# A change to a kernel

A Trainium2 kernel in Tile for eight cores. Each change is traced through the code before it is run; then its result is given, and at the end why.

## The inputs

From the reference program:

~~~python
kernel_name = 'mk_xattn_seq_d2_seqx_r8_d16588'
~~~

The reference program's inputs, by name, type and shape, before any split over the cores:

~~~text
x: bfloat16 [8, 100, 128]
ctx_1024: bfloat16 [8, 1444, 128]
L0_xattn_wq: bfloat16 [128, 1024]
L0_xattn_wk: bfloat16 [128, 1024]
L0_xattn_wv: bfloat16 [128, 1024]
L0_xattn_wo: bfloat16 [1024, 128]
L0_xattn_norm_w: bfloat16 [128]
~~~

## The kernel

This version passes the check below.

~~~python
from concourse import bass, mybir
from concourse.masks import make_identity
BF = mybir.dt.bfloat16
F32 = mybir.dt.float32
ALU = mybir.AluOpType
ACT = mybir.ActivationFunctionType
AX = mybir.AxisListType
ET = mybir.EngineType
NQ, D, NH = 100, 128, 16
NKV = 1444
NT = 12
KT = [122, 122] + [120] * 10
OFF = [sum(KT[:t]) for t in range(NT)]
KW = [128 if t % 4 < 3 and t != 1 or t == NT - 1 else KT[t] for t in range(NT)]
HEADS = [0, 2, 1, 3, *range(4, NH, 2), *range(5, NH, 2)]
GROUPS = [(0, 4), (4, 4), (8, 4), (12, 3)]
LAST = len(GROUPS) - 1
BLOCKS = [(0, 4), (4, 8), (8, 10), (10, 12)]
SHIFT2 = 30.0
def input_shard_spec():
    b = ("core_a", "core_b", "hbm")
    return {
        "x": (b, None, None), "ctx_1024": (b, None, None), "L0_xattn_wv": (None, b), "L0_xattn_wo": (b, None),
    }
def kernel(tc, ins, outs):
    with tc.manual_schedule(engines={ET.PE, ET.Activation, ET.DVE, ET.SP, ET.Pool}):
        body(tc, ins, outs)
def body(tc, ins, outs):
    nc = tc.nc
    x, ctx = ins["x"], ins["ctx_1024"]
    wq, wk, wv, wo = (ins["L0_xattn_" + k] for k in ("wq", "wk", "wv", "wo"))
    nw = ins["L0_xattn_norm_w"]
    out = outs[0]
    v, s, g, pe, sy = nc.vector, nc.scalar, nc.gpsimd, nc.tensor, nc.sync
    with tc.sbuf_pool(name="sb", bufs=1) as sb, tc.sbuf_pool(name="pp", bufs=20) as pp, tc.sbuf_pool(
        name="pl", bufs=2
    ) as pl, tc.psum_pool(name="ps", bufs=4) as ps, tc.psum_pool(name="pc", bufs=2) as pc, tc.psum_pool(
        name="pm", bufs=2
    ) as pm:
        x_sb = sb.tile([NQ, D], BF, name="x_sb")
        nw_sb = sb.tile([D, 1], BF, name="nw_sb")
        wq_sb = sb.tile([D, 256], BF, name="wq_sb")
        wk_sb = sb.tile([D, 256], BF, name="wk_sb")
        wq_my = sb.tile([D, 128], BF, name="wq_my")
        wk_my = sb.tile([D, 128], BF, name="wk_my")
        wv_sb = sb.tile([D, 128], BF, name="wv_sb")
        wo_sb = sb.tile([128, D], BF, name="wo_sb")
        cn = sb.tile([122, NT, D], BF, name="cn")
        ca = sb.tile([122, NT, 132], BF, name="ca")
        c_main = ctx[0, 0:1440, :].rearrange("(p t) d -> p t d", t=NT)
        c_rest = ctx[0, 1440:1444, :].rearrange("(p t) d -> p t d", t=2)
        sy.dma_start(out=x_sb[:], in_=x[0, :, :])
        g.dma_start(out=nw_sb[:], in_=nw[:].unsqueeze(1))
        sy.dma_start(out=wk_sb[:], in_=wk[:, 0:256])
        sy.dma_start(out=wq_sb[:], in_=wq[:, 0:256])
        sy.dma_start(out=cn[0:120, 0:4, :], in_=c_main[:, 0:4, :])
        sy.dma_start(out=cn[120:122, 0:2, :], in_=c_rest)
        sy.dma_start(out=cn[0:120, 4:NT, :], in_=c_main[:, 4:NT, :])
        pid = sy.partition_id()
        sy.dma_start(out=wq_my[:], in_=wq[:, bass.ds(pid * 128, 128)])
        sy.dma_start(out=wk_my[:], in_=wk[:, bass.ds(pid * 128, 128)])
        sy.dma_start(out=wv_sb[:], in_=wv[:, :])
        sy.dma_start(out=wo_sb[:], in_=wo[:, :])
        ones = sb.tile([128, 128], BF, name="ones")
        v.memset(ones[:], 1.0)
        ident = sb.tile([128, 128], BF, name="ident")
        make_identity(nc, ident[:])
        eps = sb.tile([128, 1], F32, name="eps")
        v.memset(eps[:], 1e-6)
        tiny = sb.tile([128, 2], F32, name="tiny")
        s.preload_act_table_set("natural_log_exp_and_others")
        qT = sb.tile([128, 2, NQ], BF, name="qT")
        cT = sb.tile([D, NKV + 8], BF, name="cT")
        v.memset(cT[:, NKV : NKV + 8], 0.0)
        v.memset(ca[:, :, D : D + 1], 1.0)
        rl_all = sb.tile([128, 17], F32, name="rl_all")
        v.memset(rl_all[:], 1.0)
        mine = sb.tile([NQ, D], BF, name="mine")
        identf = sb.tile([128, 128], F32, name="identf")
        g.tensor_copy(identf[:], ident[:])
        def warm(n, w=128):
            d = pc.tile([128, 512], F32, name="c")
            for _ in range(n):
                pe.matmul(d[:, 0:w], lhsT=ones[:, 0:128], rhs=ones[:, 0:w], start=True, stop=True)
        def warm2(n):
            d = pc.tile([128, 512], F32, name="c")
            for _ in range(n):
                pe.matmul(d[:, 0:128], lhsT=ones[:, 0:128], rhs=ones[:, 0:128], start=True, stop=True)
        wqT = sb.tile([128, 2, D], BF, name="wqT")
        wvT = sb.tile([128, 2, D], BF, name="wvT")
        g.memset(wqT[:], 0.0)
        g.memset(wvT[:], 0.0)
        wkT = sb.tile([128, 2, D], BF, name="wkT")
        wkT_my = sb.tile([128, D], BF, name="wkT_my")
        ma_my = sb.tile([128, D], BF, name="ma_my")
        ma = sb.tile([128, 8, D], BF, name="ma")
        mx_my = sb.tile([128, 3 * D], BF, name="mx_my")
        mx = sb.tile([128, 8, 3 * D], BF, name="mx")
        def share(dst, src):
            with tc.collective(replica_groups=[list(range(8))], shared_outs=[dst[:]], sems=1) as cc:
                (recv,) = cc.sems
                cc.remote_dma_broadcast_einops(dst[:], src[:], remote_sem=recv, repeat="R p f -> S p R f")
                cc.wait_inc(recv, 16, acquire=[dst[:]])
        def transpose(pool, tag, src, evacs, k=128):
            t_ps = pool.tile([128, 1024], BF, name=tag)
            pe.transpose(t_ps[:, 0:k], src, ident[0:k, 0:k])
            for f in evacs:
                f(t_ps)
        xsq = sb.tile([NQ, D], F32, name="xsq")
        st = sb.tile([NQ, 4], F32, name="st")
        dg = sb.tile([NQ, 2, NQ], BF, name="dg")
        rb = sb.tile([128, 1, NQ], F32, name="rb")
        xT = sb.tile([D, NQ], BF, name="xT")
        xnT = sb.tile([D, NQ], BF, name="xnT")
        qk = sb.tile([D, NH * NQ], BF, name="qk")
        ctp = {}
        def ctx_evac(b, eng):
            o, w = OFF[b * 4], sum(KT[b * 4 : b * 4 + 4])
            eng(cT[:, o : o + w], ctp[b][:, 0:w])
        def ctx_transpose(b, eng):
            t_ps = pm.tile([128, 1024], BF, name="m")
            o = OFF[b * 4]
            for t in range(b * 4, b * 4 + 4):
                k = KT[t]
                pe.transpose(t_ps[:, OFF[t] - o : OFF[t] - o + k], cn[0:k, t, :], ident[0:k, 0:k])
            ctp[b] = t_ps
            if eng:
                ctx_evac(b, eng)
        qkp = {}
        def qk_evac(p0, n):
            m = n * NQ // 2 if p0 < 8 else 0
            if m:
                v.tensor_copy(qk[:, p0 * NQ : p0 * NQ + m], qkp[p0][:, 0:m])
            s.copy(qk[:, p0 * NQ + m : (p0 + n) * NQ], qkp[p0][:, m : n * NQ])
        def qk_proj(p0, n):
            qkp[p0] = k_ps = pm.tile([128, 512], F32, name="m")
            for p in range(p0, p0 + n):
                h = HEADS[p]
                w = mx[:, h // 2, 0:D] if h % 2 else ma[:, h // 2, :]
                pe.matmul(k_ps[:, (p - p0) * NQ : (p - p0 + 1) * NQ], lhsT=w, rhs=xnT[:], start=True, stop=True)
        vcopy, scopy = v.tensor_copy, s.copy
        warm(16)
        transpose(pm, "m", x_sb[:], [lambda p: v.tensor_scalar(xT[:], p[:, 0:NQ], nw_sb[:], None, op0=ALU.mult)], NQ)
        s.activation(xsq[:], x_sb[:], ACT.Square, accum_out=st[:, 0:1])
        s.activation(st[:, 1:2], st[:, 0:1], ACT.Ln, bias=eps[0:NQ], scale=1.0 / D)
        s.activation(st[:, 2:3], st[:, 1:2], ACT.Exp, scale=-0.5)
        v.tensor_scalar(dg[:, 0, :], ident[0:NQ, 0:NQ], st[:, 2:3], None, op0=ALU.mult)
        v.scalar_tensor_tensor(
            dg[:, 1, :], ident[0:NQ, 0:NQ], st[:, 2:3], dg[:, 0, :], op0=ALU.mult, op1=ALU.subtract
        )
        warm(3)
        t_ps = pm.tile([128, 1024], BF, name="m")
        for j in range(2):
            pe.transpose(t_ps[:, j * D : (j + 1) * D], wk_sb[:, j * D : (j + 1) * D], ident[:])
        s.copy(wkT[:], t_ps[:, 0 : 2 * D].rearrange("p (j d) -> p j d", j=2))
        warm(2)
        q_ps = ps.tile([128, 512], F32, name="s")
        for j in range(2):
            pe.matmul(
                q_ps[:, j * NQ : (j + 1) * NQ], lhsT=wq_sb[:, j * D : (j + 1) * D], rhs=xT[:], start=True, stop=True
            )
        s.copy(qT[:], q_ps[:, 0 : 2 * NQ].rearrange("p (j q) -> p j q", j=2))
        warm(1)
        r_ps = ps.tile([128, 512], F32, name="s")
        pe.matmul(r_ps[:, 0:NQ], lhsT=ones[0:NQ, :], rhs=dg[:, 0, :], start=True, stop=False)
        c_ps = pm.tile([128, 1024], BF, name="m")
        def c_part(t0, eng):
            for t in (t0, t0 + 1):
                pe.transpose(c_ps[:, OFF[t] : OFF[t] + KT[t]], cn[0 : KT[t], t, :], ident[0 : KT[t], 0 : KT[t]])
            o, w = OFF[t0], KT[t0] + KT[t0 + 1]
            eng(cT[:, o : o + w], c_ps[:, o : o + w])
        warm(2)
        pe.matmul(r_ps[:, 0:NQ], lhsT=ones[0:NQ, :], rhs=dg[:, 1, :], start=False, stop=True)
        v.tensor_copy(rb[:, 0, :], r_ps[:, 0:NQ])
        k_ps = [ps.tile([128, 512], F32, name="s"), pc.tile([128, 512], F32, name="c")]
        for j in range(2):
            for a in range(2):
                h = slice(a * 64, a * 64 + 64)
                pe.matmul(k_ps[a][:, j * NQ : (j + 1) * NQ], lhsT=wkT[h, j, :], rhs=qT[h, j, :], start=True, stop=True)
        c_part(0, scopy)
        for j in range(2):
            v.tensor_tensor(
                qk[:, j * 200 : (j + 1) * 200].rearrange("p (t q) -> p t q", t=2),
                k_ps[j][:, 0:200].rearrange("p (t q) -> p t q", t=2), rb[:].to_broadcast([128, 2, NQ]), op=ALU.mult,
            )
        g.tensor_tensor(xnT[:], xT[:], rb[:, 0, :], op=ALU.mult)
        warm(3)
        def pair(lhsT, rhs):
            o_ps = pm.tile([128, 512], F32, name="m")
            for a in range(2):
                pe.matmul(o_ps[:, a * D : (a + 1) * D], lhsT=lhsT[:, a, :], rhs=rhs[:], start=True, stop=True)
            return o_ps
        def by_head(dst):
            return [
                lambda p: v.tensor_copy(dst[0:64, 0, :], p[0:64, 0:128]),
                lambda p: v.tensor_copy(dst[64:128, 1, :], p[64:128, 0:128]),
            ]
        def m_a():
            transpose(pc, "c", wq_my[:], by_head(wqT))
        def m_b():
            transpose(pc, "c", wk_my[:], [lambda p: v.tensor_copy(wkT_my[:], p[:, 0:128])])
        def m_c():
            o_ps = pair(wqT, wkT_my)
            v.tensor_copy(ma_my[:], o_ps[:, 0:D])
            share(ma, ma_my)
            v.tensor_copy(mx_my[:, 0:D], o_ps[:, D : 2 * D])
        sy.dma_start(out=ca[0:120, :, 0:D], in_=c_main)
        sy.dma_start(out=ca[120:122, 0:2, 0:D], in_=c_rest)
        def wvo_a():
            transpose(pm, "m", wv_sb[:], by_head(wvT))
        def wvo_b():
            o_ps = pair(wvT, wo_sb)
            v.tensor_copy(mx_my[:, D : 3 * D], o_ps[:, 0 : 2 * D])
            share(mx, mx_my)
        def wvo(p):
            h = HEADS[p]
            return mx[:, h // 2, (1 + h % 2) * D : (2 + h % 2) * D]
        CT = sb.tile([D, NH * NQ], BF, name="CT")
        xa = sb.tile([NQ, D], F32, name="xa")
        steps = [(gi, t) for gi in range(len(GROUPS)) for t in range(NT)]
        acc, pts, lss, aps = {}, {}, {}, {}
        def score_first():
            w, k = KW[0], KT[0]
            pts[0] = pt = pp.tile([128, 400], BF, name="pt")
            for a in (0, 200):
                sp = ps.tile([128, 512], F32, name="s")
                pe.matmul(sp[0:w, 0:200], lhsT=cT[:, 0:w], rhs=qk[:, a : a + 200], start=True, stop=True)
                s.activation(pt[0:k, a : a + 200], sp[0:k, 0:200], ACT.Exp)
        def score(i):
            if i == 0:
                return score_first()
            gi, t = steps[i]
            q0, n, k = GROUPS[gi][0] * NQ, GROUPS[gi][1] * NQ, KT[t]
            sp = ps.tile([128, 512], F32, name="s")
            w = KW[t]
            pe.matmul(sp[0:w, 0:n], lhsT=cT[:, OFF[t] : OFF[t] + w], rhs=qk[:, q0 : q0 + n], start=True, stop=True)
            pt = pp.tile([128, 400], BF, name="pt")
            s.activation(pt[0:k, 0:n], sp[0:k, 0:n], ACT.Exp)
            pts[i] = pt
        def add(i):
            gi, t = steps[i]
            n, k = GROUPS[gi][1] * NQ, KT[t]
            eng = v if t % 3 or gi == LAST and t == 9 else g
            if t < 3:
                lss[gi, t] = pts[i]
            else:
                ls = lss[gi, t % 3]
                eng.tensor_tensor(ls[0:k, 0:n], ls[0:k, 0:n], pts[i][0:k, 0:n], op=ALU.add)
        def merge(gi, j):
            n, k = GROUPS[gi][1] * NQ, KT[j]
            a, b = lss[gi, 1], lss[gi, j]
            v.tensor_tensor(a[0:k, 0:n], a[0:k, 0:n], b[0:k, 0:n], op=ALU.add)
        def pv(i):
            gi, t = steps[i]
            n, k = GROUPS[gi][1] * NQ, KT[t]
            if t == 0:
                acc[gi] = pc.tile([128, 512], F32, name="c")
            pe.matmul(
                acc[gi][:, 0:n], lhsT=cn[0:k, t, :], rhs=pts[i][0:k, 0:n], start=(t == 0), stop=(t == NT - 1)
            )
        def evac(gi):
            p0, nh = GROUPS[gi]
            v.tensor_copy(CT[:, p0 * NQ : (p0 + nh) * NQ], acc[gi][:, 0 : nh * NQ])
        def l_mm(l_ps, src, k, nh, first, last):
            n = nh * NQ
            for h in range(nh):
                w = min(128, n - h * NQ)
                pe.matmul(
                    l_ps[0:w, h : h + 1], lhsT=src[0:k, h * NQ : h * NQ + w], rhs=ones[0:k, 0:1],
                    start=(first and h == 0), stop=last, skip_group_check=True,
                )
        def sums(gi):
            aps[gi, "l"] = l_ps = pm.tile([128, 512], F32, name="m")
            l_mm(l_ps, lss[gi, 1], 122, GROUPS[gi][1], True, True)
        def recip(gi):
            p0, nh = GROUPS[gi]
            v.reciprocal(rl_all[0:NQ, p0 : p0 + nh], aps[gi, "l"][0:NQ, 0:nh])
        def a_mm(gi, h0, h1):
            p0 = GROUPS[gi][0]
            aps[gi, h0] = pm.tile([128, 512], F32, name="m")
            for h in range(h0, h1):
                pe.matmul(
                    aps[gi, h0][0:NQ, (h - h0) * D : (h - h0 + 1) * D], lhsT=CT[:, (p0 + h) * NQ : (p0 + h + 1) * NQ],
                    rhs=wvo(p0 + h), start=True, stop=True,
                )
        def a_add(gi, h0, h):
            p = GROUPS[gi][0] + h
            v.scalar_tensor_tensor(
                xa[:], aps[gi, h0][0:NQ, (h - h0) * D : (h - h0 + 1) * D], rl_all[0:NQ, p : p + 1], xa[:] if p else x_sb[:],
                op0=ALU.mult, op1=ALU.add,
            )
        LAG = 3
        todo = {
            0: [lambda: c_part(2, vcopy)],
            1: [m_a, lambda: ctx_transpose(1, vcopy)],
            2: [m_b],
            3: [m_c],
            5: [lambda: ctx_transpose(2, vcopy)],
            6: [wvo_a],
            7: [wvo_b],
        }
        for gi in range(1, len(GROUPS)):
            e = gi * NT - (5 if gi > 1 else 4)
            qg = (GROUPS[gi][0], 4)
            todo.setdefault(e, []).append(lambda qg=qg: qk_proj(*qg))
            todo.setdefault(e + 1, []).append(lambda qg=qg: qk_evac(*qg))
        def later(i, f, *a):
            todo.setdefault(i, []).append(lambda: f(*a))
        for gi in range(LAST):
            e = (gi + 1) * NT
            a = e + 6
            later(e + 1, merge, gi, 2)
            later(e + 2, merge, gi, 0)
            for d, f in ((e + 3, evac), (e + 5, sums), (e + 6, recip)):
                later(d, f, gi)
            nh = GROUPS[gi][1]
            for h0, h1 in ((0, 3), (3, nh)) if nh > 4 else ((0, nh),):
                later(a, a_mm, gi, h0, h1)
                for h in range(h0, h1):
                    later(a + 1 + h - h0, a_add, gi, h0, h)
                a += 6
        n_steps = len(steps)
        first_adds = {i: [] for i in range(8)}
        first_adds.update({8: range(0, 5), 9: (5, 6), 10: (7, 8, 9), 11: (10,), 12: (11,)})
        for i in range(n_steps):
            score(i)
            for j in first_adds.get(i, [i - 1]):
                add(j)
            if i >= LAG:
                pv(i - LAG)
            for f in todo.get(i, []):
                f()
        p_last = sb.tile([122, NT * NQ], BF, name="p_last")
        lq = slice((NH - 1) * NQ, NH * NQ)
        def score_last(b):
            t0, t1 = BLOCKS[b]
            sp = ps.tile([128, 512], F32, name="s")
            for t in range(t0, t1):
                pe.matmul(
                    sp[:, (t - t0) * NQ : (t - t0 + 1) * NQ], lhsT=cT[:, OFF[t] : OFF[t] + 128], rhs=qk[:, lq],
                    start=True, stop=True,
                )
            s.activation(p_last[:, t0 * NQ : t1 * NQ], sp[0:122, 0 : (t1 - t0) * NQ], ACT.Exp)
        def pv_last(b):
            for t in range(*BLOCKS[b]):
                k = KT[t]
                pe.matmul(
                    acc_last[:, 0:NQ], lhsT=cn[0:k, t, :], rhs=p_last[0:k, t * NQ : (t + 1) * NQ],
                    start=(t == 0), stop=(t == NT - 1),
                )
        def l_last_mm(b):
            for t in range(*BLOCKS[b]):
                k, w = KT[t], min(128, (NT - t) * NQ)
                pe.matmul(
                    l_last[0:w, 0:1], lhsT=p_last[0:k, t * NQ : t * NQ + w], rhs=ones[0:k, 0:1],
                    start=(t == 0), stop=(t == NT - 1),
                )
        p0, nh = GROUPS[LAST]
        score_last(0)
        add(n_steps - 1)
        pv(n_steps - 3)
        score_last(1)
        pv(n_steps - 2)
        score_last(2)
        pv(n_steps - 1)
        score_last(3)
        merge(LAST, 2)
        merge(LAST, 0)
        acc_last = pc.tile([128, 512], F32, name="c")
        l_last = ps.tile([128, 512], F32, name="s")
        for b in range(len(BLOCKS)):
            pv_last(b)
            if b < 2:
                l_last_mm(b)
        l_last_mm(2)
        l_last_mm(3)
        s.copy(CT[:, lq], acc_last[:, 0:NQ])
        evac(LAST)
        sums(LAST)
        a_mm(LAST, 0, nh)
        recip(LAST)
        v.reciprocal(rl_all[0:NQ, NH - 1 : NH], l_last[0:NQ, 0:1])
        a_sb = sb.tile([NQ, nh + 1, D], BF, name="a_sb")
        for h in range(nh):
            src, rl = aps[LAST, 0][0:NQ, h * D : (h + 1) * D], rl_all[0:NQ, p0 + h : p0 + h + 1]
            v.tensor_scalar(a_sb[:, h, :], src, rl, None, op0=ALU.mult)
        xp_ps = pm.tile([128, 512], F32, name="m")
        pe.matmul(xp_ps[:, 0:NQ], lhsT=xa[:], rhs=identf[0:NQ, 0:NQ], start=True, stop=False)
        a_last = ps.tile([128, 512], F32, name="s")
        pe.matmul(a_last[0:NQ, 0:D], lhsT=CT[:, lq], rhs=wvo(NH - 1), start=True, stop=True)
        s.mul(a_sb[:, nh, :], a_last[0:NQ, 0:D], rl_all[0:NQ, NH - 1 : NH])
        warm2(3)
        for h in range(nh):
            pe.matmul(xp_ps[:, 0:NQ], lhsT=a_sb[:, h, :], rhs=ident[0:NQ, 0:NQ], start=False, stop=False)
        pe.matmul(xp_ps[:, 0:NQ], lhsT=a_sb[:, nh, :], rhs=ident[0:NQ, 0:NQ], start=False, stop=True)
        warm2(4)
        xpT = sb.tile([D, NQ], BF, name="xpT")
        s.copy(xpT[:], xp_ps[:, 0:NQ])
        blocks = [(0, 2), (2, 6), (6, 10), (10, 12)]
        s2 = [ps.tile([128, 512], F32, name="s") for _ in blocks]
        for sp, (t0, t1) in zip(s2, blocks):
            for t in range(t0, t1):
                pe.matmul(
                    sp[:, (t - t0) * NQ : (t - t0 + 1) * NQ], lhsT=cT[:, OFF[t] : OFF[t] + 128], rhs=xpT[:],
                    start=True, stop=True,
                )
        for h in range(nh):
            a_add(LAST, 0, h)
        v.scalar_tensor_tensor(
            xa[:], a_last[0:NQ, 0:D], rl_all[0:NQ, NH - 1 : NH], xa[:], op0=ALU.mult, op1=ALU.add
        )
        p2 = sb.tile([122, NT, NQ], BF, name="p2")
        for sp, (t0, t1) in zip(s2, blocks):
            s.activation(
                p2[:, t0:t1, :], sp[0:122, 0 : (t1 - t0) * NQ].rearrange("p (t q) -> p t q", q=NQ), ACT.Exp,
                bias=-SHIFT2,
            )
        c2 = pc.tile([128, 512], F32, name="c")
        for t in range(NT):
            k = KT[t]
            pe.matmul(c2[0:NQ, 0:129], lhsT=p2[0:k, t, :], rhs=ca[0:k, t, 0:129], start=(t == 0), stop=(t == NT - 1))
        rl2 = rl_all[0:NQ, NH : NH + 1]
        v.reciprocal(rl2, c2[0:NQ, 128:129])
        v.scalar_tensor_tensor(mine[:], c2[0:NQ, 0:D], rl2, xa[:], op0=ALU.mult, op1=ALU.add)
        okt = sb.tile([128, 2, NH + 1], F32, name="okt")
        cnt = sb.tile([128, 1], BF, name="cnt")
        fl = sb.tile([1, 1], F32, name="fl")
        v.tensor_scalar(okt[:, 0, :], rl_all[:], 1e-30, None, op0=ALU.is_gt)
        v.scalar_tensor_tensor(
            okt[:, 1, :], rl_all[:], 1e26, okt[:, 0, :], op0=ALU.is_lt, op1=ALU.mult, accum_out=cnt[:]
        )
        f_ps = pm.tile([128, 512], F32, name="m")
        pe.matmul(f_ps[0:1, 0:1], lhsT=cnt[:], rhs=ones[:, 0:1], start=True, stop=True)
        v.tensor_scalar(fl[:], f_ps[0:1, 0:1], 128.0 * (NH + 1) - 0.5, None, op0=ALU.is_gt)
        H = NQ // 2
        every = sb.tile([H, 8, 2 * D], BF, name="every")
        fe = sb.tile([1, 8, 1], F32, name="fe")
        ov = out[:, :, :].rearrange("r (p t) d -> p r (t d)", t=2)
        parts = [(0, 26), (26, H)]
        with tc.collective(replica_groups=[list(range(8))], shared_outs=[every[:], fe[:]], sems=3) as cc:
            for (a, b), sem in zip(parts, cc.sems):
                cc.remote_dma_broadcast_einops(
                    every[a:b], mine[2 * a : 2 * b, :], remote_sem=sem, repeat="R (p t) f -> S p R (t f)", sizes={"t": 2}
                )
            cc.remote_dma_broadcast_einops(fe[:], fl[:], remote_sem=cc.sems[2], repeat="R p f -> S p R f")
            for (a, b), sem in zip(parts, cc.sems):
                cc.wait_inc(sem, 16, acquire=[every[a:b]])
            cc.wait_inc(cc.sems[2], 16, acquire=[fe[:]])
        for a, b in parts:
            sy.dma_start(out=ov[a:b], in_=every[a:b])
        fs = sb.tile([1, 1], F32, name="fs")
        fi = sb.tile([1, 1], mybir.dt.int32, name="fi")
        v.tensor_reduce(fs[:], fe[:, :, 0], axis=AX.X, op=ALU.add)
        v.tensor_scalar(fi[:], fs[:], 7.5, None, op0=ALU.is_lt)
        bad = nc.values_load(fi[0:1, 0:1], min_val=0, max_val=1)
        def row_softmax(lhs, m, dst):
            sp = [ps.tile([128, 512], F32, name="s") for _ in range(3)]
            w = [sum(KT[b * 4 : b * 4 + 4]) for b in range(3)]
            mx = fbp.tile([128, 8], F32, name="mx")
            p = fbp.tile([128, NKV], BF, name="p")
            pT = fbp.tile([122, NT, 128], BF, name="pT")
            for b in range(3):
                o = OFF[b * 4]
                pe.matmul(sp[b][0:m, 0 : w[b]], lhsT=lhs, rhs=cT[:, o : o + w[b]], start=True, stop=True)
                v.tensor_reduce(mx[0:m, b : b + 1], sp[b][0:m, 0 : w[b]], axis=AX.X, op=ALU.max)
            v.tensor_reduce(mx[0:m, 3:4], mx[0:m, 0:3], axis=AX.X, op=ALU.max)
            v.tensor_scalar(mx[0:m, 3:4], mx[0:m, 3:4], -1.0, None, op0=ALU.mult)
            for b in range(3):
                o = OFF[b * 4]
                s.activation(
                    p[0:m, o : o + w[b]], sp[b][0:m, 0 : w[b]], ACT.Exp, bias=mx[0:m, 3:4],
                    accum_out=mx[0:m, 4 + b : 5 + b],
                )
            v.tensor_reduce(mx[0:m, 7:8], mx[0:m, 4:7], axis=AX.X, op=ALU.add)
            v.reciprocal(mx[0:m, 7:8], mx[0:m, 7:8])
            for b in range(3):
                tp = pm.tile([128, 1024], BF, name="m")
                for t in range(b * 4, b * 4 + 4):
                    o = (t % 4) * 128
                    pe.transpose(tp[0 : KT[t], o : o + m], p[0:m, OFF[t] : OFF[t] + KT[t]], ident[0:m, 0:m])
                for t in range(b * 4, b * 4 + 4):
                    o = (t % 4) * 128
                    v.tensor_copy(pT[0 : KT[t], t, 0:m], tp[0 : KT[t], o : o + m])
            c = pc.tile([128, 512], F32, name="c")
            for t in range(NT):
                k = KT[t]
                pe.matmul(c[0:m, 0:D], lhsT=pT[0:k, t, 0:m], rhs=cn[0:k, t, :], start=(t == 0), stop=(t == NT - 1))
            v.tensor_scalar(dst, c[0:m, 0:D], mx[0:m, 7:8], None, op0=ALU.mult)
        with tc.If(bad != 0):
            with tc.sbuf_pool(name="fb", bufs=2) as fbp:
                with tc.For_i(0, NH * NQ, NQ) as q0:
                    lq = fbp.tile([D, NQ], BF, name="lq")
                    v.tensor_copy(lq[:], qk[:, bass.ds(q0, NQ)])
                    cf = fbp.tile([NQ, D], BF, name="cf")
                    row_softmax(lq[:], NQ, cf[:])
                    tp = pm.tile([128, 1024], BF, name="m")
                    pe.transpose(tp[:, 0:NQ], cf[:], ident[0:NQ, 0:NQ])
                    v.tensor_copy(CT[:, bass.ds(q0, NQ)], tp[:, 0:NQ])
                aT2 = ps.tile([128, 512], F32, name="s")
                a2 = ps.tile([128, 512], F32, name="s")
                for p in range(NH):
                    cq = CT[:, p * NQ : (p + 1) * NQ]
                    pe.matmul(aT2[:, 0:NQ], lhsT=wvo(p), rhs=cq, start=(p == 0), stop=False)
                    pe.matmul(a2[0:NQ, 0:D], lhsT=cq, rhs=wvo(p), start=(p == 0), stop=(p == NH - 1))
                pe.matmul(aT2[:, 0:NQ], lhsT=x_sb[:], rhs=ident[0:NQ, 0:NQ], start=False, stop=True)
                xpT2 = fbp.tile([D, NQ], BF, name="xpT2")
                v.tensor_copy(xpT2[:], aT2[:, 0:NQ])
                xa2 = fbp.tile([NQ, D], F32, name="xa2")
                v.tensor_tensor(xa2[:], a2[0:NQ, 0:D], x_sb[:], op=ALU.add)
                c2f = fbp.tile([NQ, D], F32, name="c2f")
                row_softmax(xpT2[:], NQ, c2f[:])
                fin = fbp.tile([128, D], BF, name="fin")
                v.memset(fin[:], 0.0)
                v.tensor_tensor(fin[0:NQ, :], c2f[:], xa2[:], op=ALU.add)
                ev2 = fbp.tile([128, 8, D], BF, name="ev2")
                with tc.collective(replica_groups=[list(range(8))], shared_outs=[ev2[:]], sems=1) as cc:
                    (recv,) = cc.sems
                    cc.remote_dma_broadcast_einops(ev2[:], fin[:], remote_sem=recv, repeat="R p f -> S p R f")
                    cc.wait_inc(recv, 16, acquire=[ev2[:]])
                sy.dma_start(out=out[:, :, :].rearrange("r q d -> q r d"), in_=ev2[0:NQ, :, :])
~~~

## The check

Each version is built for the chip and then run in the instruction-level simulator with its race detector on. The run must end, and the outputs must be finite and agree with the reference within bounds. A version can fail by a data race, a semaphore race, a deadlock, NaN or inf, wrong values, a read of memory that it has not written, or a refusal by the build. The simulator fills memory that was never written with NaN and refuses most reads of bytes that still belong to an earlier tile. Tile gives a tile its slot at its first write; tiles of one tag take their slots in the order in which the code first writes them, while other ready work may be reordered; a deadlock over slots is found when the kernel is built.

## Change 1, to the kernel above

~~~diff
--- before.py
+++ after.py
@@ -164,20 +164,24 @@
         r_ps = ps.tile([128, 512], F32, name="s")
         pe.matmul(r_ps[:, 0:NQ], lhsT=ones[0:NQ, :], rhs=dg[:, 0, :], start=True, stop=False)
         c_ps = pm.tile([128, 1024], BF, name="m")
-        def c_part(t0, eng):
+        def c_evac(t0, eng):
+            o, w = OFF[t0], KT[t0] + KT[t0 + 1]
+            eng(cT[:, o : o + w], c_ps[:, o : o + w])
+        def c_part(t0, eng=None):
             for t in (t0, t0 + 1):
                 pe.transpose(c_ps[:, OFF[t] : OFF[t] + KT[t]], cn[0 : KT[t], t, :], ident[0 : KT[t], 0 : KT[t]])
-            o, w = OFF[t0], KT[t0] + KT[t0 + 1]
-            eng(cT[:, o : o + w], c_ps[:, o : o + w])
-        warm(2)
+            if eng:
+                c_evac(t0, eng)
+        c_part(0)
+        warm(0)
         pe.matmul(r_ps[:, 0:NQ], lhsT=ones[0:NQ, :], rhs=dg[:, 1, :], start=False, stop=True)
-        v.tensor_copy(rb[:, 0, :], r_ps[:, 0:NQ])
+        s.copy(rb[:, 0, :], r_ps[:, 0:NQ])
+        c_evac(0, scopy)
         k_ps = [ps.tile([128, 512], F32, name="s"), pc.tile([128, 512], F32, name="c")]
         for j in range(2):
             for a in range(2):
                 h = slice(a * 64, a * 64 + 64)
                 pe.matmul(k_ps[a][:, j * NQ : (j + 1) * NQ], lhsT=wkT[h, j, :], rhs=qT[h, j, :], start=True, stop=True)
-        c_part(0, scopy)
         for j in range(2):
             v.tensor_tensor(
                 qk[:, j * 200 : (j + 1) * 200].rearrange("p (t q) -> p t q", t=2),
@@ -292,12 +296,12 @@
         LAG = 3
         todo = {
             0: [lambda: c_part(2, vcopy)],
-            1: [m_a, lambda: ctx_transpose(1, vcopy)],
-            2: [m_b],
+            1: [m_a, m_b],
+            2: [lambda: ctx_transpose(1, vcopy)],
             3: [m_c],
             5: [lambda: ctx_transpose(2, vcopy)],
             6: [wvo_a],
-            7: [wvo_b],
+            8: [wvo_b],
         }
         for gi in range(1, len(GROUPS)):
             e = gi * NT - (5 if gi > 1 else 4)
@@ -364,8 +368,7 @@
         score_last(2)
         pv(n_steps - 1)
         score_last(3)
-        merge(LAST, 2)
-        merge(LAST, 0)
+        evac(LAST)
         acc_last = pc.tile([128, 512], F32, name="c")
         l_last = ps.tile([128, 512], F32, name="s")
         for b in range(len(BLOCKS)):
@@ -375,15 +378,19 @@
         l_last_mm(2)
         l_last_mm(3)
         s.copy(CT[:, lq], acc_last[:, 0:NQ])
-        evac(LAST)
-        sums(LAST)
+        l_ps = pm.tile([128, 512], F32, name="m")
+        for j in (0, 1, 2):
+            l_mm(l_ps, lss[LAST, j], KT[j], nh, j == 0, j == 2)
         a_mm(LAST, 0, nh)
-        recip(LAST)
         v.reciprocal(rl_all[0:NQ, NH - 1 : NH], l_last[0:NQ, 0:1])
+        v.reciprocal(rl_all[0:NQ, p0 : p0 + nh], l_ps[0:NQ, 0:nh])
         a_sb = sb.tile([NQ, nh + 1, D], BF, name="a_sb")
-        for h in range(nh):
+        for h in (0, 2, 1):
             src, rl = aps[LAST, 0][0:NQ, h * D : (h + 1) * D], rl_all[0:NQ, p0 + h : p0 + h + 1]
-            v.tensor_scalar(a_sb[:, h, :], src, rl, None, op0=ALU.mult)
+            if h == 2:
+                s.mul(a_sb[:, h, :], src, rl)
+            else:
+                v.tensor_scalar(a_sb[:, h, :], src, rl, None, op0=ALU.mult)
         xp_ps = pm.tile([128, 512], F32, name="m")
         pe.matmul(xp_ps[:, 0:NQ], lhsT=xa[:], rhs=identf[0:NQ, 0:NQ], start=True, stop=False)
         a_last = ps.tile([128, 512], F32, name="s")
~~~

### Trace

1. The diff, hunk by hunk.
 - `c_part` splits into transposes plus `c_evac`. `c_part(0)` moves ahead of the second `r_ps` matmul, `warm(2)` becomes `warm(0)`, `rb` is written by `s.copy`, and `c_evac(0, scopy)` moves ahead of the `k_ps` matmuls. Tags: pm "m", pc "c", ps "s". Buffers: `cT`, `rb`.
 - `todo`: `m_b` moves to step 1, `ctx_transpose(1)` to step 2, `wvo_b` to step 8. Tags pc "c" and pm "m"; collective on `mx`.
 - Tail: both `merge(LAST, ...)` calls are dropped and `evac(LAST)` moves up before `acc_last`.
 - Tail: `sums`/`recip` become three `l_mm` calls into a new `l_ps` (pm "m") plus a direct reciprocal. The `a_sb` loop runs 0, 2, 1 with h=2 on ScalarE.

2. pm order at the front. First writes of tag "m" run: x transpose, wk `t_ps`, then `c_ps`. With two slots `c_ps` needs the x transpose's slot, freed by the DVE `tensor_scalar` into `xT`. That instruction waits on nothing later on PE. The wk tile is freed by `s.copy(wkT[:], ...)`, already queued. The early `c_part(0)` makes PE wait for the `cn` loads, issued by `sy` at the top. No cycle arises.

3. Does the transpose between the two `r_ps` matmuls spoil the open accumulation? The Trainium skill's PSUM page says a 1- or 2-byte transpose clears the written bits of its bank. `c_ps` is one 2 KiB bank in pm and `r_ps` another in ps, both live, so the bits of `r_ps` survive and `start=False` adds. Columns 0:122 and 122:244 have even starts and lengths, so each transposed pair fills an aligned word.

4. `warm(0)` calls `pc.tile` and then loops zero times. The tile has no first write, hence takes no slot, and the pc sequence is `warm(1)`, `k_ps[1]`, `warm(3)`. No printed line accesses the empty tile. How the builder treats a never-written tile is not printed; under the stated rule it claims nothing.

5. Who writes `rb` before its readers? `s.copy(rb[:, 0, :], r_ps[:, 0:NQ])` follows the stopping matmul. Its readers are the DVE multiply into `qk` and `g.tensor_tensor(xnT...)`, both later in code and both tracked by tile access. An fp32 PSUM read to SBUF by ScalarE is legal. ACT then runs `c_evac(0, scopy)`, which needs only `c_part(0)`. The `k_ps` matmuls need `wkT` and `qT`, whose ACT copies precede these, so ACT and PE do not hold one another.

6. `cT` coverage. `c_evac(0)` writes columns 0:244. `score_first` reads 0:128. Step 0's `c_part(2, vcopy)` still transposes and, `eng` being given, evacuates 244:484. Score 1 reads 122:244; score 2 reads 244:372; score 3, with KW 120, reads 364:484. Score 4 reads 484:612, and `ctx_transpose(1, vcopy)` in step 2 writes 484:964, two steps ahead. Nothing is read early. The PE write of `c_part(2)` into the bank ACT reads for `c_evac(0)` is a tracked pair on one tile and is serialized.

7. pc at steps 1 to 3. First writes: `k_ps[1]`, `warm(3)`, `m_a`, `m_b`, `acc[0]`. `m_a` and `m_b` take the slots of `k_ps[1]`, freed after the DVE multiply with j=1, and of the warm tile, which has no reader. `acc[0]`, written at i=3 by `pv(0)`, takes `m_a`'s slot after its two `by_head` copies. DVE queues those copies in step 1, before anything that needs `acc[0]`. `acc[1]` at i=15 takes `m_b`'s slot, freed by the `wkT_my` copy. `m_c` in step 3 finds both `wqT` and `wkT_my`.

8. pm through step 9. Order: `c_ps`, `ctx_transpose(1)` (step 2), `m_c` pair (3), `ctx_transpose(2)` (5), `wvo_a` (6), `wvo_b` (8), `qk_proj(4, 4)` (8). For gi=1, e = 12 - 4 = 8, and the append places `qk_proj` after `wvo_b` in the list. `wvo_b` takes the `ctx_transpose(2)` slot, freed by its `vcopy`; `qk_proj` takes `wvo_a`'s slot, freed by the `by_head(wvT)` copies. Both are queued on DVE at steps 5 and 6. `sums(0)` at step 17 takes `wvo_b`'s slot after the `mx_my` copy. This does not deadlock.

9. Is `mx` wanted before its later share? `qk_proj(4, 4)` covers heads 4, 6, 8, 10, all even, so it reads `ma`. The next, `qk_proj(8, 4)` at step 24 - 5 = 19, reads heads 5 and 7 from `mx`. `a_mm(0)` at step 18 reads `wvo`. Both follow step 8, and `cc.wait_inc(recv, 16, acquire=[dst[:]])` covers them. The adds of step 8 (`range(0, 5)`) now precede the `mx_my` copy on DVE and the share on any queue; they need only `pts` 0 to 4. The order of the two shares, `ma` then `mx`, is the same on all cores, so no wait meets the other's increment; each has its own `cc.sems`.

10. Early `evac(LAST)`. It stands after `pv(n_steps - 1)`, which carries `stop=True` at t=11, so `acc[3]` is complete. It writes `CT` columns 1200:1500; the later `s.copy` writes 1500:1600. `acc_last` takes the pc slot of `acc[2]`, evacuated at step 39.

11. The new sums. nh=3, n=300. j=0, k=122: h=0 covers columns 0:128, h=1 100:228, h=2 200:300 (w=100), all inside the 300 columns `score` wrote. Only j=0, h=0 has `start=True`: it clears the bank over four quadrants. Then h=1 and h=2 find clear bits and overwrite their own columns. j=1 (k=122) and j=2 (k=120) find set bits and add. Should a start at j=1 or h>0 wipe a sum? `start=(first and h == 0)` excludes it. Rows: `lss[3, 0]` holds 122 rows from t=0 with 120-row adds; `lss[3, 2]` has 120 rows, matching `KT[2]`. Without the merges all three are counted exactly once. `add(47)`, t=11, goes into `lss[3, 2]` on DVE before `l_mm` reads it in code order; Pool's adds into `lss[3, 0]` are also earlier.

12. pm at the tail: `l_ps`, `aps[LAST, 0]`, `xp_ps`. `xp_ps` waits for the reciprocal of `l_ps`. DVE runs the `l_last` reciprocal first, and that needs only `l_last_mm(3)`, issued on PE before `l_ps`. No loop results. `l_ps[0:NQ, 0:nh]` is fully written: every h has w of at least 100.

13. `s.mul(a_sb[:, h, :], src, rl)` at h=2 reads the bank DVE reads for h=0 and h=1. ScalarE and VectorE reads in one bank would collide on chip per the Trainium skill's PSUM page. Here they are two accesses on one tile, and Tile serializes same-bank pairs of two engines, giving DVE, ACT, DVE. The operand shapes match the existing `s.mul(a_sb[:, nh, :], ...)`: fp32 PSUM input, `[100, 1]` fp32 scale in SBUF, bf16 SBUF output. All three slices of `a_sb` are written before the `xp_ps` matmuls read them. Later `a_add(LAST, ...)` reads come after.

14. Weighing. No fault was followed to a failure. The riskiest new access is the three-part accumulation in `l_ps`, closed by `start=(first and h == 0)`; next is the shared-bank read by `s.mul`, closed by the per-tile bank tracking. A small doubt stays over the empty `warm(0)` tile. The expected outcome is that the version passes.

Verdict before the run: it passes the check (chance of passing: 88 in 100).

### Result

The version passed the check.

## Why change 1 passed

A near version was refused by the build:

~~~text
AssertionError: tensor_tensor: in0 and in1 cannot both be in PSUM; an instruction reads at most one non-scalar input from PSUM (copy one to SBUF first)
~~~

From that version to this one:

~~~diff
--- before.py
+++ after.py
@@ -110,4 +110,5 @@
         st = sb.tile([NQ, 4], F32, name="st")
         dg = sb.tile([NQ, 2, NQ], BF, name="dg")
+        rb = sb.tile([128, 1, NQ], F32, name="rb")
         xT = sb.tile([D, NQ], BF, name="xT")
         xnT = sb.tile([D, NQ], BF, name="xnT")
@@ -164,12 +165,17 @@
         pe.matmul(r_ps[:, 0:NQ], lhsT=ones[0:NQ, :], rhs=dg[:, 0, :], start=True, stop=False)
         c_ps = pm.tile([128, 1024], BF, name="m")
-        def c_part(t0, eng):
+        def c_evac(t0, eng):
+            o, w = OFF[t0], KT[t0] + KT[t0 + 1]
+            eng(cT[:, o : o + w], c_ps[:, o : o + w])
+        def c_part(t0, eng=None):
             for t in (t0, t0 + 1):
                 pe.transpose(c_ps[:, OFF[t] : OFF[t] + KT[t]], cn[0 : KT[t], t, :], ident[0 : KT[t], 0 : KT[t]])
-            o, w = OFF[t0], KT[t0] + KT[t0 + 1]
-            eng(cT[:, o : o + w], c_ps[:, o : o + w])
-        c_part(0, scopy)
+            if eng:
+                c_evac(t0, eng)
+        c_part(0)
         warm(0)
         pe.matmul(r_ps[:, 0:NQ], lhsT=ones[0:NQ, :], rhs=dg[:, 1, :], start=False, stop=True)
+        s.copy(rb[:, 0, :], r_ps[:, 0:NQ])
+        c_evac(0, scopy)
         k_ps = [ps.tile([128, 512], F32, name="s"), pc.tile([128, 512], F32, name="c")]
         for j in range(2):
@@ -180,7 +186,7 @@
             v.tensor_tensor(
                 qk[:, j * 200 : (j + 1) * 200].rearrange("p (t q) -> p t q", t=2),
-                k_ps[j][:, 0:200].rearrange("p (t q) -> p t q", t=2), r_ps[:, 0:NQ].unsqueeze(1).to_broadcast([128, 2, NQ]), op=ALU.mult,
+                k_ps[j][:, 0:200].rearrange("p (t q) -> p t q", t=2), rb[:].to_broadcast([128, 2, NQ]), op=ALU.mult,
             )
-        v.tensor_tensor(xnT[:], xT[:], r_ps[:, 0:NQ], op=ALU.mult)
+        g.tensor_tensor(xnT[:], xT[:], rb[:, 0, :], op=ALU.mult)
         warm(3)
         def pair(lhsT, rhs):
~~~

The easiest place to break was the step from `r_ps` to the `qk` multiply, because the change moves that copy to ScalarE. Both `k_ps` tiles, one from `ps` and one from `pc`, lie in PSUM. The multiply therefore already uses its single PSUM input on `k_ps[j][:, 0:200]`.

The near version passed `r_ps[:, 0:NQ].unsqueeze(1).to_broadcast([128, 2, NQ])` as the other input. The build refused it: "in0 and in1 cannot both be in PSUM; an instruction reads at most one non-scalar input from PSUM". That multiply is the only `tensor_tensor` in the differing lines with two PSUM inputs; the `xnT` one paired `xT` in SBUF with `r_ps`.

What keeps this version right is the SBUF tile `rb`, filled by `s.copy(rb[:, 0, :], r_ps[:, 0:NQ])` after the `stop=True` matmul and read as `rb[:].to_broadcast([128, 2, NQ])`. It also makes `g.tensor_tensor(xnT[:], xT[:], rb[:, 0, :], op=ALU.mult)` legal, since GpSimd cannot access PSUM. The kernel before the change had the same protection through `v.tensor_copy(rb[:, 0, :], r_ps[:, 0:NQ])`.

The deciding rule comes from the message. The Trainium skill's PSUM page agrees and adds that the chip reads the second such input as zeros without an error; for the near version that is not run.

The trace in hindsight. The forecast was right. Step 5 decided it for this place: it names `s.copy(rb[:, 0, :], r_ps[:, 0:NQ])` as the writer of `rb` and both readers. It checks the copy's legality, but never states that the `qk` multiply may take only one PSUM input, so the near version's risk is closed only in part. The recounts hold: 0:244, 244:484 and 484:964 in `cT`; `qk_proj` at steps 8 and 19; `evac(2)` at step 39; widths 128, 128 and 100 in `l_mm`. Step 4 left open how the builder treats the empty `warm(0)` tile; the pass shows that it is accepted here. Step 13's chip ordering is not run.

To carry over. When a change moves or removes the copy of a PSUM result, check each VectorE `tensor_tensor` that uses it: at most one of its two tensor inputs may be in PSUM. A GpSimd reader needs the value in SBUF.
